# A change to a kernel

A Trainium2 kernel in Tile for eight cores. Each change is traced through the code before it is run; then its result is given, and at the end why.

## The inputs

From the reference program:

~~~python
kernel_name = 'mk_seq_preln_d1_jaxref_r4_509993'
~~~

The reference program's inputs, by name, type and shape, before any split over the cores:

~~~text
L0_attn_x: bfloat16 [4, 1024, 256]
L0_attn_qkv_w: bfloat16 [768, 256]
L0_attn_qkv_b: bfloat16 [768]
L0_attn_proj_w: bfloat16 [256, 256]
L0_attn_proj_b: bfloat16 [256]
L0_ffn_centroids: bfloat16 [8, 256]
L0_ffn_ln_g: bfloat16 [8, 256]
L0_ffn_ln_b: bfloat16 [8, 256]
L0_ffn_w1: bfloat16 [8, 1024, 256]
L0_ffn_b1: bfloat16 [8, 1024]
L0_ffn_w2: bfloat16 [8, 256, 1024]
L0_ffn_b2: bfloat16 [8, 256]
~~~

## The kernel

This version passes the check below. Parts that the changes do not touch are left out, as marked.

~~~python
import contextlib
import numpy as np
import concourse.bass as bass
import concourse.tile as tile
from concourse import mybir
from concourse.kernels.custom_comms.mesh import tile_mesh_allgather_device
from concourse.libnrt import PhysicalAddress, get_dma_mask_from_physical, logical_to_physical_core_id
BF = mybir.dt.bfloat16
F32 = mybir.dt.float32
I16 = mybir.dt.int16
ACTF = mybir.ActivationFunctionType
OP = mybir.AluOpType
AX = mybir.AxisListType
P = 128
D = 256
H = 16
S = 1024
Q = 512
E = 8
F = 1024
C = 64
WCOLS = 4360
GROUPS = [list(range(8))]
EPS = 1e-5
SHARD = ("core_a", "core_b", "hbm")
def input_shard_spec():
    return {
        "L0_attn_x": (("core_a", "core_b"), None, None),
        "L0_ffn_w1": (SHARD, None, None),
        "L0_ffn_w2": (SHARD, None, None),
        "L0_ffn_b1": (SHARD, None),
        "L0_ffn_b2": (SHARD, None),
        "L0_ffn_ln_g": (SHARD, None),
        "L0_ffn_ln_b": (SHARD, None),
    }
def _tables():
    import ml_dtypes
    bf = ml_dtypes.bfloat16
    half = 8
    freqs = 1.0 / 10000.0 ** (np.arange(half, dtype=np.float64) / half)
    pos = np.arange(S, dtype=np.float64)
    ang = pos[:, None] * freqs[None, :]
    row = np.zeros((32, S))
    row[0:8] = np.cos(ang).T
    row[8:16] = np.cos(ang).T
    row[16:24] = np.sin(ang).T
    row[24:32] = np.sin(ang).T
    csk = np.tile(row, (4, 1))
    r = np.arange(P)[:, None]
    c = np.arange(64)[None, :]
    capq = np.stack([
        np.concatenate([np.where(r <= 2 * c + p, 1.0, 0.0), csk[:, p::2]], axis=1) for p in range(2)
    ])
    perm = np.zeros((P, 256))
    for h in range(8):
        for r_ in range(16):
            perm[h * 16 + r_, h * 32 + r_] = 1.0
        for r_ in range(8):
            perm[h * 16 + 8 + r_, h * 32 + 16 + r_] = -1.0
            perm[h * 16 + r_, h * 32 + 24 + r_] = 1.0
    ident = np.eye(P)
    dup = np.zeros((P, P))
    lsel = np.zeros((P, 4))
    for j in range(4):
        lsel[32 * j + 16, j] = 1.0
        for r_ in range(32):
            dup[32 * j + r_ % 16, 32 * j + r_] = 1.0
            dup[32 * j + 16 + r_ % 16, 32 * j + r_] = 1.0
    upper = (np.arange(P)[:, None] < np.arange(P)[None, :]).astype(np.float64)
    row0 = np.zeros((P, P))
    row0[0] = 1.0
    off = np.tile(256.0 * np.arange(E), (P, 2))
    ioe = np.tile(8.0 - np.arange(E), (P, 2))
    consta = np.concatenate([ident, perm, dup], axis=1).astype(bf)
    constb = np.concatenate([upper, np.ones((P, P)), row0, lsel, off, ioe], axis=1).astype(bf)
    slots = np.tile((np.arange(E)[:, None] * 256 + np.arange(C)[None, :]).reshape(1, -1), (P, 1)).astype(np.int16)
    return dict(csk=csk.astype(bf), capq=capq.astype(bf), consta=consta, constb=constb, slots=slots)
def kernel(tc: tile.TileContext, ins: dict, outs: list) -> None:
    nc = tc.nc
    out = outs[0]
    T = {k: nc.inline_tensor(v, name="tab_" + k) for k, v in _tables().items()}
    par = nc.sync.snap(nc.sync.partition_id() % 2, min_val=0, max_val=1)
    parq = nc.tensor.snap(nc.tensor.partition_id() % 2, min_val=0, max_val=1)
    x = ins["L0_attn_x"]
    qkv_w = ins["L0_attn_qkv_w"]
    with contextlib.ExitStack() as es:
        cp = es.enter_context(tc.sbuf_pool(name="const", bufs=1))
        wk = es.enter_context(tc.sbuf_pool(name="work", bufs=2))
        pp = es.enter_context(tc.sbuf_pool(name="pexp", bufs=8))
        psS = es.enter_context(tc.psum_pool(name="psS", bufs=2))
        psO = es.enter_context(tc.psum_pool(name="psO", bufs=1))
        psM = es.enter_context(tc.psum_pool(name="psM", bufs=3))
        def sb(shape, dt, name, pool=cp, **kw):
            kw.setdefault("tag", name)
            return pool.tile(shape, dt, name=name, **kw)
        def M(shape=(P, 512), dt=F32):
            return psM.tile(list(shape), dt, name="M")
# ... lines 98 to 103 left out
        nc.sync.dma_start(out=xk[:, 0:4, :], in_=xv[:, 0:4, :])
        wq = sb([P, 6, D], BF, "wq")
        wqv = qkv_w.rearrange("(t p) d -> p t d", p=P)
        nc.scalar.dma_start(out=wq[:, 0:4, :], in_=wqv[:, 0:4, :])
        ca = sb([P, 512], BF, "ca")
        nc.sync.dma_start(out=ca[:], in_=T["consta"][:, :])
        ident, perm, dup = ca[:, 0:128], ca[:, 128:384], ca[:, 384:512]
        bq = sb([6, P], BF, "bq")
        nc.sync.dma_start(out=bq[:], in_=ins["L0_attn_qkv_b"].rearrange("(t p) -> t p", p=P))
        w1n = sb([P, 8, D], BF, "w1n")
        nc.scalar.dma_start(out=w1n[:], in_=ins["L0_ffn_w1"][0].rearrange("(t p) d -> p t d", p=P))
        gb = sb([2, D], BF, "gb")
        nc.sync.dma_start(out=gb[0:1, :], in_=ins["L0_ffn_ln_g"][:, :])
        nc.sync.dma_start(out=gb[1:2, :], in_=ins["L0_ffn_ln_b"][:, :])
        b1o = sb([8, P], BF, "b1o")
        nc.sync.dma_start(out=b1o[:], in_=ins["L0_ffn_b1"][0].rearrange("(t p) -> t p", p=P))
        csk = sb([P, S], BF, "csk")
        nc.sync.dma_start(out=csk[:, 0:512], in_=T["csk"][:, 0:512])
        capq = sb([P, 64 + Q], BF, "capq")
        nc.sync.dma_start(out=capq[:], in_=T["capq"][bass.ds(par, 1)].rearrange("o p c -> p (o c)"))
        cap, csq = capq[:, 0:64], capq[:, 64:64 + Q]
        nc.sync.dma_start(out=wq[:, 4:6, :], in_=wqv[:, 4:6, :])
        vb = sb([P, D], BF, "vb")
        nc.sync.dma_start(out=vb[:], in_=ins["L0_attn_qkv_b"][512:768].partition_broadcast(P))
        nc.sync.dma_start(out=xk[:, 4:8, :], in_=xv[:, 4:8, :])
        w2n = sb([P, 2, F], BF, "w2n")
        nc.sync.dma_start(out=w2n[:], in_=ins["L0_ffn_w2"][0].rearrange("(t p) d -> p t d", p=P))
        nc.sync.dma_start(out=csk[:, 512:1024], in_=T["csk"][:, 512:1024])
        b2o = sb([P, D], BF, "b2o")
        nc.sync.dma_start(out=b2o[:], in_=ins["L0_ffn_b2"][0].partition_broadcast(P))
        cb = sb([P, 420], BF, "cb")
        nc.sync.dma_start(out=cb[:], in_=T["constb"][:, :])
        upper, ones, row0 = cb[:, 0:128], cb[:, 128:256], cb[:, 256:384]
        lsel, off, ioe = cb[:, 384:388], cb[:, 388:404], cb[:, 404:420]
        pw = sb([P, 2, D], BF, "pw")
        nc.sync.dma_start(out=pw[:], in_=ins["L0_attn_proj_w"].rearrange("(t p) d -> p t d", p=P))
        cen = sb([E, D], BF, "cen")
        nc.sync.dma_start(out=cen[:], in_=ins["L0_ffn_centroids"][:, :])
        xq = sb([P, 4, D], BF, "xq")
        nc.sync.dma_start(
            out=xq[:].unsqueeze(2),
            in_=x[0].rearrange("(t p two) d -> p t two d", t=4, p=P, two=2)[:, :, bass.ds(par, 1), :],
        )
        pb = sb([P, D], BF, "pb")
        nc.sync.dma_start(out=pb[:], in_=ins["L0_attn_proj_b"][:].partition_broadcast(P))
        pbr = sb([2, P], BF, "pbr")
        nc.sync.dma_start(out=pbr[:], in_=ins["L0_attn_proj_b"].rearrange("(t p) -> t p", p=P))
        slots = sb([P, 512], I16, "slots")
        nc.sync.dma_start(out=slots[:], in_=T["slots"][:, :])
        v32 = sb([P, 8, H, 32], BF, "v32")
        xT = sb([P, 2, S], BF, "xT")
        xh = sb([P, 8, D], BF, "xh")
        mv = sb([P, 8, 2], F32, "mv")
        wT = sb([P, 2, 2, 512], BF, "wT")
        bT = sb([P, 6], BF, "bT")
        bias = sb([P, 2, 4], F32, "bias")
        k32 = sb([P, 4, S], BF, "k32")
        q32 = sb([P, 4, Q], BF, "q32")
        wvT = sb([P, 2, D], BF, "wvT")
        mine = sb([P, WCOLS], BF, "mine")
        every = sb([P, 8, WCOLS], BF, "every")
        w1r = sb([P, 2, F], BF, "w1r")
        gbT = sb([P, 2, 2], F32, "gbT")
        lnbT = sb([P, 2], BF, "lnbT")
        b1T = sb([P, 8], F32, "b1T")
        b1p = sb([P, 8], BF, "b1p")
        attnT = sb([P, 4, Q], BF, "attnT")
        pwp = sb([P, 2, H, 32], BF, "pwp")
        projT = sb([P, 4, 272], BF, "projT")
        xqT = sb([P, 2, Q], BF, "xqT")
        cT = sb([P, 2, 16], BF, "cT")
        pbT = sb([P, 2], BF, "pbT")
        mv2 = sb([P, 4, 2], F32, "mv2")
        hat = sb([P, 4, D], BF, "hat")
        base = sb([P, 4, D], F32, "base", tag="xk")
        alpha = sb([P, 4], F32, "alpha")
        oh = sb([P, 4, 8], BF, "oh")
        pos = sb([P, 4], F32, "pos")
        sel = sb([P, 4, 512], BF, "sel", tag="w1n")
        selT = sb([P, 2, 4, 256], BF, "selT", tag="xh")
        xg = sb([P, 2, 2, 512], BF, "xg")
        ysb = sb([P, 2, 4, D], BF, "ysb", tag="w1r")
        cep = sb([P, 4, D], BF, "cep")
        fin = sb([P, 2, 512], BF, "fin")
        allf = sb([P, 8, 2, 512], BF, "allf")
        def ln_stats(hf):
            for t in range(4 * hf, 4 * hf + 4):
                st = wk.tile([P, 6], F32, name="st")
                nc.vector.bn_stats(out=st[:], in_=xk[:, t, :])
                nc.vector.bn_aggr(out=mv[:, t, :], in_=st[:])
            r = sb([P, 4], F32, "l1_%d" % hf)
            nc.vector.tensor_scalar(out=r[:], in0=mv[:, 4 * hf:4 * hf + 4, 1], scalar1=EPS, scalar2=None, op0=OP.add)
            nc.gpsimd.tensor_tensor(out=r[:], in0=r[:], in1=mhalf[:], op=OP.pow)
            lnr[hf] = r
        lnr = {}
        def ln_xh(hf):
            r = lnr[hf]
            for tt in range(4):
                t = 4 * hf + tt
                nc.vector.tensor_scalar(out=xh[:, t, :], in0=xk[:, t, :], scalar1=mv[:, t, 0:1],
                                        scalar2=r[:, tt:tt + 1], op0=OP.subtract, op1=OP.mult)
        def ln_T(hf, d):
            ps = M((P, 512), BF)
            for tt in range(4):
                nc.tensor.transpose(out=ps[:, tt * P:(tt + 1) * P], in_=xh[:, 4 * hf + tt, d * P:(d + 1) * P],
                                    identity=ident)
            if d == 1 and hf == 0:
                nc.scalar.copy(out=xT[:, d, hf * 512:(hf + 1) * 512], in_=ps[:])
            else:
                nc.vector.tensor_copy(out=xT[:, d, hf * 512:(hf + 1) * 512], in_=ps[:])
        def qkw(qk):
            ps2 = psS.tile([P, 2, 512], F32, name="S")
            for d in range(2):
                for rt in range(2):
                    nc.tensor.matmul(out=ps2[:, d, rt * 256:(rt + 1) * 256],
                                     lhsT=wq[:, 2 * qk + rt, d * P:(d + 1) * P], rhs=perm, start=True, stop=True)
            nc.scalar.copy(out=wT[:, :, qk, :], in_=ps2[:])
        def qkbias():
            ps = M((P, 6), BF)
            nc.tensor.transpose(out=ps[:], in_=bq[:], identity=ident[0:6, 0:6])
            nc.vector.tensor_copy(out=bT[:], in_=ps[:])
            ps = M((P, 8))
            for qk in range(2):
                for g in range(4):
                    nc.tensor.matmul(out=ps[:, qk * 4 + g:qk * 4 + g + 1], lhsT=perm[:, (g % 2) * P:(g % 2 + 1) * P],
                                     rhs=bT[:, 2 * qk + g // 2:2 * qk + g // 2 + 1], start=True, stop=True)
            nc.vector.tensor_copy(out=bias[:].rearrange("p a b -> p (a b)"), in_=ps[:])
        qtmp = {}
        def do_k(hf, g):
            ps = M()
            for d in range(2):
                nc.tensor.matmul(out=ps[:], lhsT=wT[:, d, 1, g * P:(g + 1) * P],
                                 rhs=xT[:, d, hf * 512:(hf + 1) * 512], start=(d == 0), stop=(d == 1))
            nc.vector.scalar_tensor_tensor(out=k32[:, g, hf * 512:(hf + 1) * 512], in0=ps[:],
                                           scalar=bias[:, 1, g:g + 1], in1=csk[:, hf * 512:(hf + 1) * 512],
                                           op0=OP.add, op1=OP.mult)
        def do_q(hf, g):
            ps = M((P, 2, 256))
            for d in range(2):
                nc.tensor.matmul(out=ps[:, 0, :], lhsT=wT[:, d, 0, g * P:(g + 1) * P],
                                 rhs=xT[:, d, hf * 512:(hf + 1) * 512][:, bass.ds(parq, 256, 2)],
                                 start=(d == 0), stop=(d == 1))
            qt = wk.tile([P, 256], BF, name="qt")
            nc.vector.scalar_tensor_tensor(out=qt[:], in0=ps[:, 0, :], scalar=bias[:, 0, g:g + 1],
                                           in1=csq[:, hf * 256:(hf + 1) * 256], op0=OP.add, op1=OP.mult)
            qtmp[hf, g] = (ps, qt)
        def do_qdup(hf, g):
            ps, qt = qtmp.pop((hf, g))
            nc.tensor.matmul(out=ps[:, 1, :], lhsT=dup, rhs=qt[:], start=True, stop=True)
            nc.vector.tensor_copy(out=q32[:, g, hf * 256:(hf + 1) * 256], in_=ps[:, 1, :])
        def wv():
            ps = M((P, 2, D), BF)
            for d in range(2):
                for rt in range(2):
                    nc.tensor.transpose(out=ps[:, d, rt * P:(rt + 1) * P], in_=wq[:, 4 + rt, d * P:(d + 1) * P],
                                        identity=ident)
            nc.scalar.copy(out=wvT[:], in_=ps[:])
        def do_v(k2):
            ps = M((P, 2, D))
            for i in range(2):
                kt = 2 * k2 + i
                for d in range(2):
                    nc.tensor.matmul(out=ps[:, i, :], lhsT=xT[:, d, kt * P:(kt + 1) * P], rhs=wvT[:, d, :],
                                     start=(d == 0), stop=(d == 1))
            nc.vector.tensor_tensor(out=v32[:, 2 * k2:2 * k2 + 2, :, 0:16],
                                    in0=ps[:].rearrange("p i (h r) -> p i h r", r=16),
                                    in1=vb[:].rearrange("p (h r) -> p h r", r=16).unsqueeze(1).to_broadcast(
                                        [P, 2, H, 16]), op=OP.add)
        def w_small():
            ps = M((P, 12), BF)
            for d in range(2):
                nc.tensor.transpose(out=ps[:, 2 * d:2 * d + 2], in_=gb[:, d * P:(d + 1) * P], identity=ident[0:2, 0:2])
            nc.tensor.transpose(out=ps[:, 4:12], in_=b1o[:], identity=ident[0:8, 0:8])
            nc.vector.tensor_copy(out=gbT[:].rearrange("p a b -> p (a b)"), in_=ps[:, 0:4])
            nc.vector.tensor_copy(out=lnbT[:], in_=ps[:, 0:4].rearrange("p (a b) -> p a b", b=2)[:, :, 1])
            nc.vector.tensor_copy(out=b1T[:], in_=ps[:, 4:12])
        def do_w(i):
# ... lines 281 to 288 left out
            else:
                for k in range(8):
                    ft, dt = (i - 2) * 4 + k // 2, k % 2
                    nc.tensor.transpose(out=ps[:, k, :], in_=w2n[:, dt, ft * P:(ft + 1) * P], identity=ident)
                if i == 2:
                    nc.scalar.copy(out=mine[:, i * 1024:(i + 1) * 1024], in_=pf)
                else:
                    nc.vector.tensor_copy(out=mine[:, i * 1024:(i + 1) * 1024], in_=pf)
        def w_bias():
            ps = M((P, 8))
            for i in range(16):
                ft, d = i // 2, i % 2
                nc.tensor.matmul(out=ps[:, ft:ft + 1], lhsT=w1r[:, d, ft * P:(ft + 1) * P], rhs=lnbT[:, d:d + 1],
                                 start=(d == 0), stop=(d == 1))
            nc.vector.tensor_tensor(out=b1p[:], in0=ps[:], in1=b1T[:], op=OP.add)
            nc.vector.tensor_scalar(out=mine[:, 4096:4104], in0=b1p[:], scalar1=-1.0, scalar2=None, op0=OP.mult)
            ps = M((P, D))
            for ft in range(8):
                nc.tensor.matmul(out=ps[:], lhsT=b1p[:, ft:ft + 1].to_broadcast([P, P]),
                                 rhs=mine[:, 2048 + ft * 256:2048 + (ft + 1) * 256], start=(ft == 0), stop=(ft == 7))
            nc.vector.tensor_tensor(out=mine[:, 4104:4360], in0=ps[:], in1=b2o[:], op=OP.add)
        ptiles = {}
        def widths(hf, m):
            res = []
            o = 0
            for kt in (2 * m, 2 * m + 1):
                c0 = max(0, 64 * kt - 256 * hf)
                res.append((kt, c0, 256 - c0, o))
                o += 256 - c0
            return res, o
        stiles = {}
        def do_s(u):
            with tc.high_priority():
                do_s_(u)
        def do_e(u):
            with tc.high_priority():
                do_e_(u)
        def do_s_(u):
            hf, g, m, pr = u
            res, W = widths(hf, m)
            ps = psS.tile([P, 2, 512], F32, name="S")
            for kt, c0, w, o in res:
                for jj in range(2):
                    j = 2 * pr + jj
                    nc.tensor.matmul(out=ps[:, jj, o:o + w],
                                     lhsT=k32[32 * j:32 * j + 32, g, kt * P:(kt + 1) * P],
                                     rhs=q32[32 * j:32 * j + 32, g, hf * 256 + c0:hf * 256 + 256],
                                     start=True, stop=True)
            stiles[u] = ps
        def do_e_(u):
            hf, g, m, pr = u
            res, W = widths(hf, m)
            ps = stiles.pop(u)
            pt = pp.tile([P, 2, 512], BF, name="pt")
            nc.scalar.activation(out=pt[:, :, 0:W], in_=ps[:, :, 0:W], func=ACTF.Exp, scale=0.25)
            if 2 * m >= 4 * hf:
                w0 = res[0][2]
                v = pt[:, :, 0:2 * w0].rearrange("p j (b c) -> p j b c", b=2)[:, :, :, 0:64]
                nc.gpsimd.tensor_tensor(out=v, in0=v,
                                        in1=cap.unsqueeze(1).unsqueeze(1).to_broadcast([P, 2, 2, 64]), op=OP.mult)
            ptiles[u] = pt
        otiles = {}
        def do_pv(hf, g, m):
            res, W = widths(hf, m)
            if m == 0:
                otiles[hf, g] = psO.tile([P, 256], F32, name="O")
            o_ = otiles[hf, g]
            pts = [ptiles.pop((hf, g, m, pr)) for pr in range(2)]
            for kt, c0, w, o in res:
                for j in range(4):
                    nc.tensor.matmul(out=o_[32 * j:32 * j + 32, c0:256], lhsT=v32[:, kt, 4 * g + j, :],
                                     rhs=pts[j // 2][:, j % 2, o:o + w], start=(kt == 0), stop=(kt == 4 * hf + 3),
                                     skip_group_check=True)
        ntmp = {}
        def norm_a(hf, g):
            o_ = otiles.pop((hf, g))
            oa = wk.tile([P, 256], BF, name="oa", bufs=5)
            nc.vector.tensor_copy(out=oa[:], in_=o_[:])
            ntmp[hf, g] = oa
        def norm_b(hf, g):
            oa = ntmp[hf, g]
            ps = M((P, 2, 4))
            for qt in range(2):
                nc.tensor.matmul(out=ps[:, qt, :], lhsT=oa[:, qt * P:(qt + 1) * P], rhs=lsel, start=True, stop=True)
            rl = wk.tile([P, 2, 4], BF, name="rl")
            with nc.allow_low_precision("reciprocal of the softmax sum feeds a bf16 product"):
                nc.vector.reciprocal(out=rl[:], in_=ps[:])
            rx = wk.tile([P, 2, 4, 32], BF, name="rx")
            nc.vector.tensor_copy(out=rx[:], in_=rl[:].unsqueeze(3).to_broadcast([P, 2, 4, 32]))
            ntmp[hf, g] = (oa, rx)
        def norm_c(hf, g):
            oa, rx = ntmp.pop((hf, g))
            lb = M((P, 256))
            for qt in range(2):
                nc.tensor.matmul(out=lb[:, qt * P:(qt + 1) * P],
                                 lhsT=rx[:, qt].rearrange("p a b -> p (a b)"), rhs=ident, start=True, stop=True)
            nc.vector.tensor_tensor(out=attnT[:, g, hf * 256:(hf + 1) * 256], in0=oa[:], in1=lb[:], op=OP.mult)
        chl = sb([E, 2, D], BF, "chl")
        def prep_0():
            nc.gpsimd.tensor_copy(out=pwp[:, :, :, 0:16], in_=pw[:].rearrange("p t (h r) -> p t h r", r=16))
            sm = sb([E, 1], F32, "sm")
            nc.vector.tensor_reduce(out=sm[:], in_=cen[:], axis=AX.X, op=OP.add)
            nc.vector.tensor_scalar(out=sm[:], in0=sm[:], scalar1=1.0 / D, scalar2=None, op0=OP.mult)
            cc_ = sb([E, D], F32, "cc_")
            nc.vector.tensor_scalar(out=cc_[:], in0=cen[:], scalar1=sm[:], scalar2=None, op0=OP.subtract)
            nc.vector.tensor_copy(out=chl[:, 0, :], in_=cc_[:])
            nc.vector.tensor_tensor(out=chl[:, 1, :], in0=cc_[:], in1=chl[:, 0, :], op=OP.subtract)
        def prep_T(dt):
            ps = M((P, 4, P), BF)
            for g in range(4):
                nc.tensor.transpose(out=ps[:, g, :],
                                    in_=pwp[:, dt, 4 * g:4 * g + 4, :].rearrange("p a b -> p (a b)"), identity=ident)
            nc.vector.tensor_copy(out=projT[:, :, dt * P:(dt + 1) * P], in_=ps[:])
        def prep_c():
            ps = M((P, 36), BF)
            for d in range(2):
                for i in range(2):
                    nc.tensor.transpose(out=ps[:, d * 16 + i * 8:d * 16 + i * 8 + 8],
                                        in_=chl[:, i, d * P:(d + 1) * P], identity=ident[0:8, 0:8])
            nc.tensor.transpose(out=ps[:, 32:34], in_=pbr[:], identity=ident[0:2, 0:2])
            nc.vector.tensor_copy(out=cT[:].rearrange("p a b -> p (a b)"), in_=ps[:, 0:32])
            nc.vector.tensor_copy(out=pbT[:], in_=ps[:, 32:34])
        def prep_cw():
            ps = M((P, 4, 8))
            for g in range(4):
                for i in range(4):
                    dt, hl = i // 2, i % 2
                    nc.tensor.matmul(out=ps[:, g, :],
                                     lhsT=pwp[:, dt, 4 * g:4 * g + 4, :].rearrange("p a b -> p (a b)"),
                                     rhs=cT[:, dt, hl * 8:hl * 8 + 8], start=(i == 0), stop=(i == 3))
            nc.vector.tensor_copy(out=projT[:, :, 256:264], in_=ps[:])
            nc.vector.tensor_tensor(out=projT[:, :, 264:272], in0=ps[:], in1=projT[:, :, 256:264], op=OP.subtract)
        def prep_x(d):
            ps = M((P, 4, P), BF)
            for t in range(4):
                nc.tensor.transpose(out=ps[:, t, :], in_=xq[:, t, d * P:(d + 1) * P], identity=ident)
            nc.vector.tensor_copy(out=xqT[:, d, :], in_=ps[:].rearrange("p a b -> p (a b)"))
        x2ps = {}
        def proj_pre(t):
            ps = M((P, 272))
            x2ps[t] = ps
            nc.tensor.matmul(out=ps[:, 0:256], lhsT=ident, rhs=xq[:, t, :], start=True, stop=False,
                             skip_group_check=True)
            nc.tensor.matmul(out=ps[:, 0:256], lhsT=row0, rhs=pb[:], start=False, stop=False, skip_group_check=True)
            for d in range(2):
                nc.tensor.matmul(out=ps[:, 256:272], lhsT=xqT[:, d, t * P:(t + 1) * P], rhs=cT[:, d, :],
                                 start=False, stop=False, skip_group_check=True)
                nc.tensor.matmul(out=ps[:, 256:272], lhsT=pbT[:, d:d + 1].to_broadcast([P, P]), rhs=cT[:, d, :],
                                 start=False, stop=False, skip_group_check=True)
        def proj_g(t, g):
            nc.tensor.matmul(out=x2ps[t][:], lhsT=attnT[:, g, t * P:(t + 1) * P], rhs=projT[:, g, :], start=False,
                             stop=(g == 3), skip_group_check=True)
        def proj_n(t, g):
            if ("norm", 0, g) not in done:
                assert any(q[3] == ("norm", 0, g) for q in fq), g
                need(("norm", 0, g))
            proj_g(t, g)
        gt = {}
        iv = ioe.rearrange("p (t e) -> p t e", e=8)
        def gate_a(hf):
            ts = [2 * hf, 2 * hf + 1]
            aff = wk.tile([P, 2, 8], F32, name="aff")
            for i, t in enumerate(ts):
                nc.vector.tensor_reduce(out=aff[:, i, :], in_=x2ps[t][:, 256:272].rearrange("p (a e) -> p e a", a=2),
                                        axis=AX.X, op=OP.add)
            mx = wk.tile([P, 2], F32, name="mx")
            nc.vector.tensor_reduce(out=mx[:], in_=aff[:], axis=AX.X, op=OP.max)
            sc = wk.tile([P, 2, 8], F32, name="sc")
            nc.vector.tensor_tensor(out=sc[:], in0=aff[:], in1=mx[:].unsqueeze(2).to_broadcast([P, 2, 8]), op=OP.is_ge)
            nc.vector.tensor_tensor(out=sc[:], in0=sc[:], in1=iv, op=OP.mult)
            fi = wk.tile([P, 2], F32, name="fi")
            nc.vector.tensor_reduce(out=fi[:], in_=sc[:], axis=AX.X, op=OP.max)
            o2 = oh[:, 2 * hf:2 * hf + 2, :]
            nc.vector.tensor_tensor(out=o2, in0=iv, in1=fi[:].unsqueeze(2).to_broadcast([P, 2, 8]), op=OP.is_equal)
            for t in ts:
                st = wk.tile([P, 6], F32, name="st")
                nc.vector.bn_stats(out=st[:], in_=x2ps[t][:, 0:256])
                nc.vector.bn_aggr(out=mv2[:, t, :], in_=st[:])
            gt[hf] = mx
        def gate_b(hf):
            ts = [2 * hf, 2 * hf + 1]
            mx = gt.pop(hf)
            o2 = oh[:, 2 * hf:2 * hf + 2, :]
            rk = M((P, 2, 8))
            nc.tensor.matmul(out=rk[:], lhsT=ident, rhs=off.rearrange("p (t e) -> p t e", e=8), start=True, stop=False,
                             skip_group_check=True)
            nc.tensor.matmul(out=rk[:], lhsT=upper, rhs=o2, start=False, stop=False, skip_group_check=True)
            nc.tensor.matmul(out=rk[:, 1, :], lhsT=ones, rhs=oh[:, 2 * hf, :], start=False, stop=True,
                             skip_group_check=True)
            var = mv2[:, 2 * hf:2 * hf + 2, 1]
            rh = wk.tile([P, 2], F32, name="rh")
            nc.vector.tensor_scalar(out=rh[:], in0=var, scalar1=1.0 + EPS, scalar2=EPS * EPS, op0=OP.mult, op1=OP.add)
            nc.gpsimd.tensor_tensor(out=rh[:], in0=rh[:], in1=mhalf[:, 0:2], op=OP.pow)
            p8 = wk.tile([P, 2, 8], F32, name="p8")
            nc.vector.tensor_tensor(out=p8[:], in0=rk[:], in1=o2, op=OP.mult)
            nc.vector.tensor_reduce(out=pos[:, 2 * hf:2 * hf + 2], in_=p8[:], axis=AX.X, op=OP.add)
            for t in ts:
                nc.vector.tensor_scalar(out=sel[:, t, :], in0=slots[:], scalar1=pos[:, t:t + 1], scalar2=None,
                                        op0=OP.is_equal)
            for i, t in enumerate(ts):
                nc.vector.tensor_scalar(out=hat[:, t, :], in0=x2ps[t][:, 0:256], scalar1=mv2[:, t, 0:1],
                                        scalar2=rh[:, i:i + 1], op0=OP.subtract, op1=OP.mult)
            rr = wk.tile([P, 2], F32, name="rr")
            nc.vector.tensor_scalar(out=rr[:], in0=var, scalar1=EPS, scalar2=None, op0=OP.add)
            nc.gpsimd.tensor_tensor(out=rr[:], in0=rr[:], in1=mhalf[:, 0:2], op=OP.pow)
            th = wk.tile([P, 2], F32, name="th")
            nc.gpsimd.tensor_tensor(out=th[:], in0=mx[:], in1=rr[:], op=OP.mult)
            mr = wk.tile([P, 2], F32, name="mr")
            nc.gpsimd.tensor_tensor(out=mr[:], in0=mv2[:, 2 * hf:2 * hf + 2, 0], in1=rr[:], op=OP.mult)
            r1 = wk.tile([P, 2], F32, name="r1")
            nc.gpsimd.tensor_scalar(out=r1[:], in0=rr[:], scalar1=1.0, scalar2=None, op0=OP.add)
            for i, t in enumerate(ts):
                nc.vector.tensor_scalar(out=base[:, t, :], in0=x2ps[t][:, 0:256], scalar1=r1[:, i:i + 1],
                                        scalar2=mr[:, i:i + 1], op0=OP.mult, op1=OP.subtract)
            gt[hf] = th
        def gate_alpha(hf):
            th = gt.pop(hf)
            nc.scalar.activation(out=th[:], in_=th[:], func=ACTF.Tanh, scale=0.5)
            nc.gpsimd.tensor_scalar(out=alpha[:, 2 * hf:2 * hf + 2], in0=th[:], scalar1=0.5, scalar2=0.5, op0=OP.mult,
                                    op1=OP.add)
        def gather(hf, d):
            ps = M()
            for i in range(2):
                t = 2 * hf + i
                nc.tensor.matmul(out=ps[:], lhsT=hat[:, t, d * P:(d + 1) * P], rhs=sel[:, t, :],
                                 start=(i == 0), stop=(i == 1))
            if hf == 1 and d == 1:
                nc.scalar.copy(out=xg[:, hf, d, :], in_=ps[:])
            else:
                nc.vector.tensor_copy(out=xg[:, hf, d, :], in_=ps[:])
        def mkselT(hf):
            ps = psM.tile([P, 4, 256], BF, name="M")
            for pr in range(4):
                for i in range(2):
                    nc.tensor.transpose(out=ps[:, pr, i * P:(i + 1) * P],
                                        in_=sel[:, 2 * hf + i, pr * P:(pr + 1) * P], identity=ident)
            if hf == 1:
                nc.scalar.copy(out=selT[:, hf], in_=ps[:])
            else:
                nc.vector.tensor_copy(out=selT[:, hf], in_=ps[:])
        hts = {}
        def ffn1(hf, e):
            if hf == 1 and e % 2 == 0:
                ps = psS.tile([P, 8, C], F32, name="S")
            else:
                ps = M((P, 8, C))
            for f in range(8):
                for d in range(2):
                    nc.tensor.matmul(out=ps[:, f, :],
                                     lhsT=every[:, e, d * 1024 + f * P:d * 1024 + (f + 1) * P],
                                     rhs=xg[:, hf, d, e * C:(e + 1) * C], start=(d == 0), stop=(d == 1))
            ht = wk.tile([P, 8, C], BF, name="ht", bufs=4)
            nc.vector.tensor_tensor(out=ht[:], in0=ps[:],
                                    in1=every[:, e, 4096:4104].unsqueeze(2).to_broadcast([P, 8, C]), op=OP.max)
            hts[hf, e] = ht
        def ffn2(hf, pr):
            ps = psO.tile([P, D], F32, name="O") if hf == 1 else M((P, D))
            h2 = [hts.pop((hf, 2 * pr + i)) for i in range(2)]
            for f in range(8):
                for i in range(2):
                    nc.tensor.matmul(out=ps[64 * i:64 * i + 64, :], lhsT=h2[i][:, f, :],
                                     rhs=every[:, 2 * pr + i, 2048 + f * 256:2048 + (f + 1) * 256],
                                     start=(f == 0), stop=(f == 7), skip_group_check=True)
            nc.vector.tensor_tensor(out=ysb[:, hf, pr, :], in0=ps[:], in1=cep[:, pr, :], op=OP.add)
        def mkcep():
            ev = every[:, :, 4104:4360].rearrange("p (r two) d -> p two r d", two=2)
            for i in range(2):
                nc.vector.tensor_copy(out=cep[64 * i:64 * i + 64], in_=ev[64 * i:64 * i + 64, i])
        def combine(hf, i):
            t = 2 * hf + i
            ps = M((P, D))
            for pr in range(4):
                nc.tensor.matmul(out=ps[:], lhsT=selT[:, hf, pr, i * P:(i + 1) * P], rhs=ysb[:, hf, pr, :],
                                 start=(pr == 0), stop=(pr == 3))
            nc.vector.scalar_tensor_tensor(out=fin[:, hf, i * D:(i + 1) * D], in0=ps[:], scalar=alpha[:, t:t + 1],
                                           in1=base[:, t, :], op0=OP.mult, op1=OP.add)
        def store(hf):
            ov = out.rearrange("b (t q two) d -> b q two t d", t=4, q=P, two=2)
            for b in range(4):
                for p2 in range(2):
                    c = 2 * b + p2
                    src = fin[:, hf, :] if c == 0 else allf[:, c, hf, :]
                    eng = nc.sync
                    eng.dma_start(out=ov[b][:, p2, 2 * hf:2 * hf + 2, :],
                                  in_=src.rearrange("p (t d) -> p t d", t=2))
        from collections import deque
        fq = deque()
        done = set()
        def add(cost, fn, *a, tag=None):
            fq.append((cost, fn, a, tag))
        def run1():
            c, fn, a, tag = fq.popleft()
            fn(*a)
            done.add(tag)
            return c
        def pump(b):
            while fq and b > 0:
                if fq[0][1] is norm_b and fq[0][2] not in ntmp:
                    break
                if fq[0][1] is mkcep and n < 32:
                    break
                b -= run1()
        def need(tag):
            while tag not in done and fq:
                run1()
        units = [(0, g, m, pr) for g in range(4) for m in range(2) for pr in range(2)]
        units += [(1, g, m, pr) for g in range(4) for m in range(4) for pr in range(2)]
        EN = mybir.EngineType
        cc = es.enter_context(tc.collective(replica_groups=GROUPS, shared_outs=[every[:], allf[:]], sems=3))
        with tc.manual_schedule(engines={EN.PE, EN.Activation, EN.DVE, EN.Pool}):
            nc.scalar.activation(out=warm[:], in_=warm[:], func=ACTF.Exp)
            nc.gpsimd.memset(v32[:], 0.0)
            nc.gpsimd.memset(v32[:, :, :, 16:17], 1.0)
            qkw(1)
            ln_stats(0)
            qkw(0)
            qkbias()
            w_small()
            ln_xh(0)
            ln_T(0, 0)
            ln_T(0, 1)
            do_q(0, 0)
            do_k(0, 0)
            do_qdup(0, 0)
            do_w(0)
            do_s(units[0])
            do_s(units[1])
            wv()
            do_q(0, 1)
            do_k(0, 1)
            do_qdup(0, 1)
            done.add(("qk", 0, 1))
            do_v(0)
            do_v(1)
            done.add("vA")
            nc.gpsimd.memset(pwp[:], 0.0)
            ln_stats(1)
        with contextlib.nullcontext():
            def gath():
                inc = cc.remote_dma_broadcast_einops(every[:], mine[:], remote_sem=cc.sems[2],
                                                     repeat="R p f -> S p R f")
                cc.wait_inc(cc.sems[2], inc, acquire=[every[:]])
            add(.45, do_w, 1)
            add(.45, do_w, 2)
            add(.45, do_w, 3)
            add(.22, do_q, 0, 2)
            add(.45, do_k, 0, 2)
            add(.11, do_qdup, 0, 2, tag=("qk", 0, 2))
            add(.5, w_bias)
            add(.22, do_q, 0, 3)
            add(.45, do_k, 0, 3)
            add(0., ln_xh, 1)
            add(.11, do_qdup, 0, 3, tag=("qk", 0, 3))
            add(.0, gath)
            add(.22, ln_T, 1, 0)
            add(.22, ln_T, 1, 1)
            for g in range(4):
                add(.22, do_q, 1, g)
                add(.45, do_k, 1, g)
                add(.11, do_qdup, 1, g, tag=("qk", 1, g))
                if g == 0:
                    add(.3, do_v, 2)
# ... lines 651 to 664 left out
                if g == 1:
                    for t in range(2):
                        add(.3, proj_pre, t)
                        for gg in range(4):
                            add(.11, proj_g, t, gg)
                    add(.4, gate_a, 0)
                    add(.4, gate_b, 0)
                    add(0., gate_alpha, 0)
            for d in range(2):
                add(.43, gather, 0, d)
            add(.43, mkselT, 0)
            add(0., mkcep)
            for pr in range(4):
                add(.43, ffn1, 0, 2 * pr)
                if pr > 0:
                    add(.43, ffn2, 0, pr - 1)
                add(.43, ffn1, 0, 2 * pr + 1)
            add(.86, ffn2, 0, 3)
            add(.43, combine, 0, 0)
            add(.43, combine, 0, 1)
            pend = []
            def flush(k):
                while len(pend) > k:
                    hf, g, m = pend.pop(0)
                    if hf == 0 and g == 0:
                        need("vA")
                    if hf == 1 and g == 0 and m == 2:
                        need("vB")
                    do_pv(hf, g, m)
                    if m == (1 if hf == 0 else 3):
                        norm_a(hf, g)
                        if hf == 1 and g < 3:
                            i = min(1, len(fq))
                            fq.insert(i, (.1, norm_b, (hf, g), None))
                            fq.insert(min(i + 2, len(fq)), (.1, norm_c, (hf, g), ("norm", hf, g)))
            for n, u in enumerate(units):
                do_e(u)
                if n == 16:
                    flush(0)
                if n + 2 < len(units):
                    v = units[n + 2]
                    if v[2] == 0 and v[3] == 0 and v[:2] != (0, 0):
                        need(("qk", v[0], v[1]))
                    do_s(v)
                if u[3] == 1:
# ... lines 710 to 714 left out
                run1()
            for t in (2, 3):
                proj_pre(t)
                for gg in range(3):
                    proj_g(t, gg)
            norm_b(1, 3)
            norm_c(1, 3)
            for t in (2, 3):
                proj_g(t, 3)
            gate_a(1)
            gate_b(1)
            for d in range(2):
                gather(1, d)
            mkselT(1)
            gate_alpha(1)
            ffn1(1, 0)
            ffn1(1, 1)
            for pr in range(4):
                if pr < 3:
                    ffn1(1, 2 * pr + 2)
                    ffn1(1, 2 * pr + 3)
                ffn2(1, pr)
            combine(1, 0)
            combine(1, 1)
        for hf in range(2):
            for arm in tc.SwitchCoreId([EN.Pool, EN.SP], n=128):
                rank = arm.logical % 8
                if rank == 0:
                    n = 0
                    for r in range(1, 8):
                        src = logical_to_physical_core_id(arm.logical + r)
                        n += get_dma_mask_from_physical(src, arm.pa.phys).bit_count()
                    cc.wait_inc(cc.sems[hf], n, acquire=[allf[:, :, hf, :]])
                    store(hf)
                else:
                    dst = logical_to_physical_core_id(arm.logical - rank)
                    pa = PhysicalAddress.from_phys(dst)
                    cc.remote_dma(allf[:, rank, hf, :], fin[:, hf, :], remote_sem=cc.sems[hf], pid=pa.pnc,
                                  routing_id=pa.rid, dma_engine_mask=get_dma_mask_from_physical(arm.pa.phys, dst))
~~~

## The check

Each version is built for the chip and then run in the instruction-level simulator with its race detector on. The run must end, and the outputs must be finite and agree with the reference within bounds. A version can fail by a data race, a semaphore race, a deadlock, NaN or inf, wrong values, a read of memory that it has not written, or a refusal by the build. The simulator fills memory that was never written with NaN and refuses most reads of bytes that still belong to an earlier tile. Tile gives a tile its slot at its first write; tiles of one tag take their slots in the order in which the code first writes them, while other ready work may be reordered; a deadlock over slots is found when the kernel is built.

## Change 1, to the kernel above

~~~diff
--- before.py
+++ after.py
@@ -8,6 +8,7 @@
 BF = mybir.dt.bfloat16
 F32 = mybir.dt.float32
 I16 = mybir.dt.int16
+I32 = mybir.dt.int32
 ACTF = mybir.ActivationFunctionType
 OP = mybir.AluOpType
 AX = mybir.AxisListType
@@ -22,6 +23,8 @@
 WCOLS = 4360
 GROUPS = [list(range(8))]
 EPS = 1e-5
+SAFE = 4 * (70 / 72) ** 2
+OVN = C + 0.5
 SHARD = ("core_a", "core_b", "hbm")
 def input_shard_spec():
     return {
@@ -49,7 +52,7 @@
     r = np.arange(P)[:, None]
     c = np.arange(64)[None, :]
     capq = np.stack([
-        np.concatenate([np.where(r <= 2 * c + p, 1.0, 0.0), csk[:, p::2]], axis=1) for p in range(2)
+        np.concatenate([np.where(r <= 2 * c + p, 1.0, 0.0), csk[:, p::2], 2.0 * r + p], axis=1) for p in range(2)
     ])
     perm = np.zeros((P, 256))
     for h in range(8):
@@ -70,9 +73,10 @@
     row0 = np.zeros((P, P))
     row0[0] = 1.0
     off = np.tile(256.0 * np.arange(E), (P, 2))
+    hm = (np.arange(P)[:, None] // 32 == np.arange(16)[None, :] % 4).astype(np.float64)
     ioe = np.tile(8.0 - np.arange(E), (P, 2))
     consta = np.concatenate([ident, perm, dup], axis=1).astype(bf)
-    constb = np.concatenate([upper, np.ones((P, P)), row0, lsel, off, ioe], axis=1).astype(bf)
+    constb = np.concatenate([upper, np.ones((P, P)), row0, lsel, off, ioe, hm], axis=1).astype(bf)
     slots = np.tile((np.arange(E)[:, None] * 256 + np.arange(C)[None, :]).reshape(1, -1), (P, 1)).astype(np.int16)
     return dict(csk=csk.astype(bf), capq=capq.astype(bf), consta=consta, constb=constb, slots=slots)
 def kernel(tc: tile.TileContext, ins: dict, outs: list) -> None:
@@ -119,7 +123,7 @@
         nc.sync.dma_start(out=b1o[:], in_=ins["L0_ffn_b1"][0].rearrange("(t p) -> t p", p=P))
         csk = sb([P, S], BF, "csk")
         nc.sync.dma_start(out=csk[:, 0:512], in_=T["csk"][:, 0:512])
-        capq = sb([P, 64 + Q], BF, "capq")
+        capq = sb([P, 64 + Q + 1], BF, "capq")
         nc.sync.dma_start(out=capq[:], in_=T["capq"][bass.ds(par, 1)].rearrange("o p c -> p (o c)"))
         cap, csq = capq[:, 0:64], capq[:, 64:64 + Q]
         nc.sync.dma_start(out=wq[:, 4:6, :], in_=wqv[:, 4:6, :])
@@ -131,7 +135,7 @@
         nc.sync.dma_start(out=csk[:, 512:1024], in_=T["csk"][:, 512:1024])
         b2o = sb([P, D], BF, "b2o")
         nc.sync.dma_start(out=b2o[:], in_=ins["L0_ffn_b2"][0].partition_broadcast(P))
-        cb = sb([P, 420], BF, "cb")
+        cb = sb([P, 436], BF, "cb")
         nc.sync.dma_start(out=cb[:], in_=T["constb"][:, :])
         upper, ones, row0 = cb[:, 0:128], cb[:, 128:256], cb[:, 256:384]
         lsel, off, ioe = cb[:, 384:388], cb[:, 388:404], cb[:, 404:420]
@@ -186,6 +190,7 @@
         cep = sb([P, 4, D], BF, "cep")
         fin = sb([P, 2, 512], BF, "fin")
         allf = sb([P, 8, 2, 512], BF, "allf")
+        EN = mybir.EngineType
         def ln_stats(hf):
             for t in range(4 * hf, 4 * hf + 4):
                 st = wk.tile([P, 6], F32, name="st")
@@ -340,7 +345,7 @@
             res, W = widths(hf, m)
             ps = stiles.pop(u)
             pt = pp.tile([P, 2, 512], BF, name="pt")
-            nc.scalar.activation(out=pt[:, :, 0:W], in_=ps[:, :, 0:W], func=ACTF.Exp, scale=0.25)
+            nc.scalar.activation(out=pt[:, :, 0:W], in_=ps[:, :, 0:W], func=ACTF.Exp, scale=asc[:])
             if 2 * m >= 4 * hf:
                 w0 = res[0][2]
                 v = pt[:, :, 0:2 * w0].rearrange("p j (b c) -> p j b c", b=2)[:, :, :, 0:64]
@@ -571,6 +576,153 @@
                     eng = nc.sync
                     eng.dma_start(out=ov[b][:, p2, 2 * hf:2 * hf + 2, :],
                                   in_=src.rearrange("p (t d) -> p t d", t=2))
+        flags = {}
+        atf = sb([P, 1], F32, "atf")
+        asc = sb([P, 1], F32, "asc")
+        gr = sb([P, 2], F32, "gr")
+        def gram(qk):
+            ps = M((P, 4, 32))
+            for g in range(4):
+                for j in range(4):
+                    for d in range(2):
+                        w = wT[:, d, qk, g * P + 32 * j:g * P + 32 * j + 32]
+                        nc.tensor.matmul(out=ps[32 * j:32 * j + 32, g, :], lhsT=w, rhs=w, start=(d == 0),
+                                         stop=(d == 1), skip_group_check=True)
+            rs = wk.tile([P, 4], F32, name="rs")
+            nc.vector.tensor_reduce(out=rs[:], in_=ps[:], axis=AX.X, op=OP.add, apply_absolute_value=True)
+            b2 = wk.tile([P, 4], F32, name="b2")
+            nc.gpsimd.tensor_tensor(out=b2[:], in0=bias[:, qk, :], in1=bias[:, qk, :], op=OP.mult)
+            nc.gpsimd.tensor_tensor(out=rs[:], in0=rs[:], in1=b2[:], op=OP.add)
+            nc.vector.tensor_reduce(out=gr[:, qk:qk + 1], in_=rs[:], axis=AX.X, op=OP.max)
+        def gram_flag():
+            g16 = wk.tile([P, 2], BF, name="g16")
+            nc.vector.tensor_copy(out=g16[:], in_=gr[:])
+            ps = M((P, 2, P))
+            for qk in range(2):
+                nc.tensor.matmul(out=ps[:, qk, :], lhsT=g16[:, qk:qk + 1].to_broadcast([P, P]), rhs=ident, start=True,
+                                 stop=True)
+            m2 = wk.tile([P, 2], F32, name="m2")
+            nc.vector.tensor_reduce(out=m2[:], in_=ps[:], axis=AX.X, op=OP.max)
+            nc.vector.tensor_tensor(out=atf[:], in0=m2[:, 0:1], in1=m2[:, 1:2], op=OP.mult)
+            nc.vector.tensor_scalar(out=asc[:], in0=atf[:], scalar1=SAFE, scalar2=0.25, op0=OP.is_le, op1=OP.mult)
+        def check(hf):
+            ps = M((P, 8))
+            for i in range(2):
+                nc.tensor.matmul(out=ps[0:1, :], lhsT=ones[:, 0:1], rhs=oh[:, 2 * hf + i, :], start=(i == 0),
+                                 stop=(i == 1))
+            mn = wk.tile([1, 1], F32, name="mn")
+            nc.vector.tensor_reduce(out=mn[:], in_=ps[0:1, :], axis=AX.X, op=OP.max)
+            fl = wk.tile([1, 2], I32, name="fl")
+            nc.gpsimd.tensor_scalar(out=fl[:, 0:1], in0=asc[0:1, :], scalar1=0.125, scalar2=None, op0=OP.is_lt)
+            nc.gpsimd.tensor_scalar(out=fl[:, 1:2], in0=mn[:], scalar1=OVN, scalar2=None, op0=OP.is_gt)
+            nc.gpsimd.tensor_tensor(out=fl[:, 1:2], in0=fl[:, 0:1], in1=fl[:, 1:2], op=OP.add)
+            flags[hf] = fl
+        def exact_attn(hf):
+            qlim = wk.tile([P, 2], F32, name="qlim", bufs=1)
+            for i in range(2):
+                nc.vector.tensor_scalar(out=qlim[:, i:i + 1], in0=capq[:, 576:577], scalar1=256.0 * (2 * hf + i),
+                                        scalar2=None, op0=OP.add)
+            hm = wk.tile([P, 16], F32, name="hm", bufs=1)
+            nc.vector.tensor_copy(out=hm[:], in_=cb[:, 420:436])
+            sx = sb([P, S], F32, "sx", tag="xT")
+            px = sb([P, S], BF, "px", tag="csk")
+            pT = sb([P, 8, P], BF, "pT", tag="wT")
+            mk = sb([P, S], F32, "mk", tag="w2n")
+            kxa = sb([P, 1536], BF, "kxa", tag="wq")
+            kx, ao = kxa[:, 0:1024], kxa[:, 1024:1536]
+            qx = wk.tile([P, P], BF, name="qx", bufs=1)
+            vx = wk.tile([P, 8, 32], BF, name="vx", bufs=1)
+            sm4 = wk.tile([P, 4], F32, name="sm4", bufs=1)
+            with tc.For_i(0, 2) as t:
+                q0 = t * P + hf * 256
+                nc.gpsimd.iota(mk[:], pattern=[[1, S]], base=0, channel_multiplier=0,
+                               allow_small_or_imprecise_dtypes=True)
+                nc.vector.tensor_scalar(out=mk[:], in0=mk[:], scalar1=qlim[:, bass.ds(t, 1)], scalar2=-4e9,
+                                        op0=OP.is_gt, op1=OP.mult)
+                with tc.For_i(0, 16) as h:
+                    nc.vector.tensor_scalar(out=qx[:].unsqueeze(1), in0=q32[:, bass.ds(h // 4, 1), bass.ds(q0, P)],
+                                            scalar1=hm[:, bass.ds(h, 1)], scalar2=None, op0=OP.mult)
+                    nc.vector.tensor_copy(out=kx.unsqueeze(1), in_=k32[:, bass.ds(h // 4, 1), :])
+                    nc.vector.tensor_copy(out=vx[:].unsqueeze(2), in_=v32[:, :, bass.ds(h, 1), :])
+                    ps = psS.tile([P, 2, 512], F32, name="S")
+                    for c in range(2):
+                        nc.tensor.matmul(out=ps[:, c, :], lhsT=qx[:], rhs=kx[:, c * 512:(c + 1) * 512], start=True,
+                                         stop=True)
+                    nc.vector.tensor_tensor(out=sx[:], in0=ps[:].rearrange("p a b -> p (a b)"), in1=mk[:], op=OP.add)
+                    nc.vector.tensor_reduce(out=sm4[:, 0:1], in_=sx[:], axis=AX.X, op=OP.max)
+                    nc.vector.tensor_scalar(out=sm4[:, 1:2], in0=sm4[:, 0:1], scalar1=-0.25, scalar2=None,
+                                            op0=OP.mult)
+                    nc.scalar.activation(out=px[:], in_=sx[:], func=ACTF.Exp, bias=sm4[:, 1:2], scale=0.25)
+                    nc.vector.tensor_reduce(out=sm4[:, 2:3], in_=px[:], axis=AX.X, op=OP.add)
+                    nc.vector.reciprocal(out=sm4[:, 3:4], in_=sm4[:, 2:3])
+                    nc.vector.tensor_scalar(out=px[:], in0=px[:], scalar1=sm4[:, 3:4], scalar2=None, op0=OP.mult)
+                    pt_ = M((P, 8, P), BF)
+                    for kt in range(8):
+                        nc.tensor.transpose(out=pt_[:, kt, :], in_=px[:, kt * P:(kt + 1) * P], identity=ident)
+                    nc.scalar.copy(out=pT[:], in_=pt_[:])
+                    po = psO.tile([P, 32], F32, name="O")
+                    for kt in range(8):
+                        nc.tensor.matmul(out=po[:], lhsT=pT[:, kt, :], rhs=vx[:, kt, :], start=(kt == 0),
+                                         stop=(kt == 7))
+                    nc.vector.tensor_copy(out=ao[:, bass.ds(h * 32, 32)], in_=po[:])
+                pa = M((P, 4, P), BF)
+                for g in range(4):
+                    nc.tensor.transpose(out=pa[:, g, :], in_=ao[:, g * P:(g + 1) * P], identity=ident)
+                nc.vector.tensor_copy(out=attnT[:, :, bass.ds(q0, P)], in_=pa[:])
+            for t in (2 * hf, 2 * hf + 1):
+                proj_pre(t)
+                for g in range(4):
+                    proj_g(t, g)
+            gate_a(hf)
+            gate_b(hf)
+            gate_alpha(hf)
+        def exact_ffn(hf):
+            ts = (2 * hf, 2 * hf + 1)
+            hT = sb([P, 2, 256], BF, "hT", tag="wq")
+            acc = sb([P, 2, D], F32, "acc", tag="csk")
+            nc.vector.memset(acc[:], 0.0)
+            ps = M((P, 2, 256), BF)
+            for d in range(2):
+                for i, t in enumerate(ts):
+                    nc.tensor.transpose(out=ps[:, d, i * P:(i + 1) * P], in_=hat[:, t, d * P:(d + 1) * P],
+                                        identity=ident)
+            nc.vector.tensor_copy(out=hT[:], in_=ps[:])
+            hx = wk.tile([P, 256], BF, name="hx", bufs=1)
+            nb = wk.tile([P, 1], F32, name="nb", bufs=1)
+            yx = sb([P, 2, D], F32, "yx", tag="w2n")
+            ohf = wk.tile([P, 2], F32, name="ohf", bufs=1)
+            with tc.For_i(0, E) as e:
+                nc.vector.tensor_copy(out=yx[:], in_=every[:, bass.ds(e, 1), 4104:4360].to_broadcast([P, 2, D]))
+                nc.vector.tensor_copy(out=ohf[:].unsqueeze(2), in_=oh[:, ts[0]:ts[0] + 2, bass.ds(e, 1)])
+                with tc.For_i(0, 8) as f:
+                    def ev(o, w):
+                        return every[:, bass.ds(e, 1), bass.ds(o, w)].rearrange("p a b -> p (a b)")
+                    ph = M((P, 256))
+                    for d in range(2):
+                        nc.tensor.matmul(out=ph[:], lhsT=ev(f * P + d * 1024, P), rhs=hT[:, d, :], start=(d == 0),
+                                         stop=(d == 1))
+                    nc.vector.tensor_copy(out=nb[:], in_=ev(f + 4096, 1))
+                    nc.vector.tensor_scalar(out=hx[:], in0=ph[:], scalar1=nb[:], scalar2=None, op0=OP.max)
+                    py = M((P, 2, D))
+                    for i in range(2):
+                        nc.tensor.matmul(out=py[:, i, :], lhsT=hx[:, i * P:(i + 1) * P], rhs=ev(f * 256 + 2048, 256),
+                                         start=True, stop=True)
+                    nc.vector.tensor_tensor(out=yx[:], in0=yx[:], in1=py[:], op=OP.add)
+                for i in range(2):
+                    nc.vector.scalar_tensor_tensor(out=acc[:, i, :], in0=yx[:, i, :], scalar=ohf[:, i:i + 1],
+                                                   in1=acc[:, i, :], op0=OP.mult, op1=OP.add)
+            for i, t in enumerate(ts):
+                nc.vector.scalar_tensor_tensor(out=fin[:, hf, i * D:(i + 1) * D], in0=acc[:, i, :],
+                                               scalar=alpha[:, t:t + 1], in1=base[:, t, :], op0=OP.mult, op1=OP.add)
+        def guard(hf):
+            fl = flags.pop(hf)
+            ENG = [EN.PE, EN.Activation, EN.DVE, EN.Pool, EN.SP]
+            va = nc.values_load(fl[0:1, 1:2], engines=ENG, skip_runtime_bounds_check_because="only compared")
+            vs = nc.values_load(fl[0:1, 0:1], engines=ENG, skip_runtime_bounds_check_because="only compared")
+            with tc.If(va > 0):
+                with tc.If(vs > 0):
+                    exact_attn(hf)
+                exact_ffn(hf)
         from collections import deque
         fq = deque()
         done = set()
@@ -593,7 +745,6 @@
                 run1()
         units = [(0, g, m, pr) for g in range(4) for m in range(2) for pr in range(2)]
         units += [(1, g, m, pr) for g in range(4) for m in range(4) for pr in range(2)]
-        EN = mybir.EngineType
         cc = es.enter_context(tc.collective(replica_groups=GROUPS, shared_outs=[every[:], allf[:]], sems=3))
         with tc.manual_schedule(engines={EN.PE, EN.Activation, EN.DVE, EN.Pool}):
             nc.scalar.activation(out=warm[:], in_=warm[:], func=ACTF.Exp)
@@ -603,6 +754,9 @@
             ln_stats(0)
             qkw(0)
             qkbias()
+            gram(1)
+            gram(0)
+            gram_flag()
             w_small()
             ln_xh(0)
             ln_T(0, 0)
@@ -680,8 +834,10 @@
                     add(.43, ffn2, 0, pr - 1)
                 add(.43, ffn1, 0, 2 * pr + 1)
             add(.86, ffn2, 0, 3)
+            add(0., check, 0)
             add(.43, combine, 0, 0)
             add(.43, combine, 0, 1)
+            add(0., guard, 0)
             pend = []
             def flush(k):
                 while len(pend) > k:
@@ -727,6 +883,7 @@
                 gather(1, d)
             mkselT(1)
             gate_alpha(1)
+            check(1)
             ffn1(1, 0)
             ffn1(1, 1)
             for pr in range(4):
@@ -736,6 +893,7 @@
                 ffn2(1, pr)
             combine(1, 0)
             combine(1, 1)
+            guard(1)
         for hf in range(2):
             for arm in tc.SwitchCoreId([EN.Pool, EN.SP], n=128):
                 rank = arm.logical % 8
~~~

### Trace

1. Hunks in the diff's order.
   - Names `I32`, `SAFE` (4·(70/72)² = 3.78) and `OVN` (64.5).
   - `_tables`: `capq` gains a column `2.0 * r + p`; `constb` gains `hm`, 16 columns.
   - Tiles `capq` 577 wide, `cb` 436 wide; `EN` moves up.
   - `do_e_`: `scale=asc[:]` replaces 0.25.
   - New functions `gram`, `gram_flag`, `check`, `exact_attn`, `exact_ffn`, `guard`. They use tags M, S, O, and reuse xT, csk, wT, w2n, wq.
   - `gram(1)`, `gram(0)`, `gram_flag()` go after `qkbias()` in the manual schedule.
   - `check` and `guard` enter the queue `fq` for half 0 and the tail for half 1.

2. Tables. 64 + 512 + 1 = 577, so `capq[:, 576:577]` is the last column; its values reach 255, exact in bf16. `constb` is 128·3 + 4 + 16 + 16 + 16 = 436, and `cb[:, 420:436]` is `hm`. The `capq` DMA copies one whole layer of its table and the `cb` DMA a whole table, so the shapes agree.

3. `gram` on the PE. `out=ps[32 * j:32 * j + 32, g, :]` with lhsT and rhs `[128, 32]` lands on column tile j. For g=0, j=0: d=0 starts, d=1 accumulates, then j=1 goes to another quadrant. Does g=1, j=0 with start spoil g=0? The Trainium skill's PSUM page says a first matmul clears written-bits over bank × quadrant, not data. Group (0,0) is finished by then, so its sums stay. All 128 partitions × 128 columns are written by g=3, j=3, before the reduce reads them.

4. Engines of `gram`. DVE reduces PSUM into `rs`; Pool reads only `bias`, `b2` and `rs` in SBUF, so Pool touches no PSUM. DVE then takes the max into `gr[:, qk:qk + 1]`. Could the manual order close a cycle? DVE's max waits for Pool's add, which waits for DVE's earlier reduce. Pool's earlier work is two memsets and `ln_stats(0)`'s power, whose DVE input precedes. M needs one slot per call out of three, each released by a DVE read earlier in DVE's order. No cycle follows.

5. `gram_flag`: `gr` has both columns written by then. `ps[p, qk, m]` is `g16[m, qk]` through `ident`; the second start clears only bits. `asc` becomes 0.25 or 0 on all partitions, before the first `do_e`, which sits in the later loop. A scale of `[128,1]` fp32 is a legal pointer operand. With 0.25 the exponent is as before; with 0 it is exp(0)=1, finite, leaving the result to the guarded path.

6. `check(0)`: out `[1, 8]` from `ones[:, 0:1]` over two `oh` tiles, accumulated in one group. `mn` is fp32 in SBUF, so Pool may read it. `fl[:, 0:1]` and then `fl[:, 1:2]` are both written before the add and before `values_load`. `gate_a(0)` wrote `oh` earlier in `fq`.

7. Is the guarded attention right if it runs? Column q0 + r with q0 = t·128 + hf·256 is token 256·(2hf+t) + 2r + par, the value in `qlim`. `hm` keeps partitions of head h % 4, while `h // 4` picks the group. h=0 uses group 0, rows 0 to 31; h=6 uses group 1, rows 64 to 95; h=15 uses group 3, rows 96 to 127. `po` column 16 is the sum of normalised p, about 1, and `pwp` is zero there. `ao` transposes in four blocks to `attnT[:, :, ds(q0, 128)]`, the layout of `norm_c`.

8. Reused tags. `sx` is 4096 bytes, as `xT`; `px` 2048, as `csk`; `pT` 2048 in `wT`'s 4096; `mk` 4096, as `w2n`; `kxa` 3072, as `wq`. Are old readers still to come? `do_q`, `do_k`, `do_v` of half 1, `do_w` and `wv` all stand before `guard` in `fq` or in the manual part. (do_w is partly left out.) `hT`, `acc`, `yx` then follow `kxa`, `px`, `mk`, whose last uses are above. `q32`, `k32`, `v32` are complete by then.

9. `exact_ffn`: `ev(f * P + d * 1024, P)` matches `ffn1`'s weight columns; f=7, d=1 ends at 2048. `ev(f * 256 + 2048, 256)` ends at 4096, `ev(f + 4096, 1)` at 4104. `py` is 2 × 256 fp32, one bank, and each of its groups is a single matmul. `acc` is memset before its first read, and `yx` is initialised per expert.

10. Slots of M inside `exact_attn`: `x2ps` for two t plus `rk` is three, equal to `bufs=3`; `pa` has been read before. Outside, each queued M tile before `guard` has its reader queued before it too. That holds.

11. Slots of S and O are the dangerous ones. `exact_attn` writes an S tile (two slots) and an O tile (one slot). If `guard(0)` is popped by `pump` in mid-loop, `stiles` holds two units and `otiles` holds a half-accumulated O. O would be released by `norm_a`, which needs later `do_e`, which needs later S tiles, ordered after the S inside the If. As the If is scheduled as one unit, that would be a cycle.

12. When is it popped? `mkcep` is blocked while `n < 32`. Behind it stand 8 × .43 + 3 × .43 + .86 + .86 = 6.45 of cost, plus .4 of norms inserted. Sixteen pumps remain (n = 32, 33, ..., 47). A small budget per pump would empty it only around the last pump or leave it to the final draining `run1()`; a large one would empty it earlier. The budgets are in the left-out lines 710 to 714.

13. At the very end the S tiles have been read, and the remaining `do_pv` and `norm_a` of group 3 need no new S tile, so they can be placed ahead of the If. Then no cycle. Nothing printed shows an earlier pop.

14. Control flow. Both loads name all five engines, so the loop barriers inside the Ifs find every engine on the same branch. `vs` implies `va`, since flag 1 is the sum. `guard(1)` is in the tail, where `otiles` and `stiles` are empty and the earlier S and O users, `ffn1(1, e)` and `ffn2(1, pr)`, have their readers before it. `fin` is overwritten before the remote DMA or `store` reads it.

15. Low precision: every new reduce and the reciprocal write fp32 (`rs`, `gr`, `m2`, `mn`, `sm4`), unlike `rl`, so no permission is needed. New work tiles add roughly 2 KiB per partition; the total cannot be formed, as `xk` and others are left out.

16. Weighing: values, operands and tags close. The riskiest new access is the O and S tile in `exact_attn(0)`; the line favouring safety is `if fq[0][1] is mkcep and n < 32`, which with 6.45 of cost behind it pushes `guard` to the loop's end. A build deadlock over slots is the leading alternative. The forecast is a pass.

Verdict before the run: it passes the check (chance of passing: 63 in 100).

### Result

The version passed the check.

## Why change 1 passed

A near version deadlocked:

~~~text
concourse.bass_interp.DeadlockException: Deadlock detected!
Tile kx_1641 (needed by I-1628, BassTileConditionalBlock from kernel.py::722) is waiting for a slot of tag 'w1r' of pool 'const' (bufs=1); all of that tag's slots are held by ysb_194.
If the tiles on a line above must be live at the same time, raise bufs= for their tag or give some of them another tag.
Core 0, ins I-1849, InstMatmult from kernel.py::435 deadlocked waiting for instruction I-1779, InstMatmult from kernel.py::687 to start in instruction I-1849
Core 0, ins I-1849, InstMatmult from kernel.py::435 deadlocked waiting for instruction I-1820, InstMatmult from kernel.py::708 to start in instruction I-1849
[cut]
~~~

From that version to this one:

~~~diff
--- before.py
+++ after.py
@@ -629,7 +629,7 @@
             pT = sb([P, 8, P], BF, "pT", tag="wT")
             mk = sb([P, S], F32, "mk", tag="w2n")
-            ao = sb([P, 512], BF, "ao", tag="wq")
+            kxa = sb([P, 1536], BF, "kxa", tag="wq")
+            kx, ao = kxa[:, 0:1024], kxa[:, 1024:1536]
             qx = wk.tile([P, P], BF, name="qx", bufs=1)
-            kx = sb([P, S], BF, "kx", tag="w1r")
             vx = wk.tile([P, 8, 32], BF, name="vx", bufs=1)
             sm4 = wk.tile([P, 4], F32, name="sm4", bufs=1)
@@ -643,5 +643,5 @@
                     nc.vector.tensor_scalar(out=qx[:].unsqueeze(1), in0=q32[:, bass.ds(h // 4, 1), bass.ds(q0, P)],
                                             scalar1=hm[:, bass.ds(h, 1)], scalar2=None, op0=OP.mult)
-                    nc.vector.tensor_copy(out=kx[:].unsqueeze(1), in_=k32[:, bass.ds(h // 4, 1), :])
+                    nc.vector.tensor_copy(out=kx.unsqueeze(1), in_=k32[:, bass.ds(h // 4, 1), :])
                     nc.vector.tensor_copy(out=vx[:].unsqueeze(2), in_=v32[:, :, bass.ds(h, 1), :])
                     ps = psS.tile([P, 2, 512], F32, name="S")
~~~

`exact_attn` borrows slots from single-buffered tags, so each borrowed tag must have lost its last reader before the `guard(0)` conditional. The passing version puts `kx` beside `ao` in `kxa`, tag `wq`. `wq` is read by `qkw` and `wv`, both traced in the manual section, long before `add(0., guard, 0)`. The sizes fit: `wq` is 6 × 256 bf16, 3072 bytes, and `kxa` is 1536 bf16, 3072 bytes.

The near version gave `kx` the tag `w1r`, which `ysb` also uses: `ysb = sb([P, 2, 4, D], BF, "ysb", tag="w1r")`. `ysb` holds both halves. `ffn2(0, ...)` fills half 0 before `guard(0)`, but `ffn2(1, ...)` and `combine(1, ...)` use half 1 after it. The message says exactly this: `kx_1641`, needed by a `BassTileConditionalBlock`, waits for `w1r`, "held by ysb_194".

The conditional therefore needs a slot that only later code frees. That later code needs M tiles whose turn in the tag comes after those inside the conditional, so the cycle closes there. Counted from the diff's hunk headers, line 435 is the first matmul of `proj_pre`; the lines it waits for, 687 and 708, are the transpose and the `py` matmul in `exact_ffn`, inside the conditional. A conditional is scheduled as one unit, so the slot is needed whether or not the branch would be taken. The rule comes from the message and Tile's slot behaviour.

On a chip. No chip run of this version is shown, and a pass in the simulator leaves that open.

The trace in hindsight. Step 8 decided it: it asked of each borrowed tag whether old readers were still to come, and named `wv` as standing before `guard`; `qkw`, the other `wq` reader, also stands before it. 

Step 8's claim for `do_v` of half 1 leans on left-out queue lines, since of those calls only `do_v, 2` is printed. Step 12 rests on the unprinted pump budgets, and step 13's reordering of `do_pv` and `norm_a` was a guess. The pass settles that the S and O slots of `guard(0)` close no cycle in this build; it does not show which of those two reasons held. Step 16 ranked S and O riskiest, while the near version broke on a const tag.

To carry over. When code inside a conditional block borrows a `bufs=1` tag, list every reader and writer of that tag's current tile and check that none traced after the block has to wait for the block or for work behind it; a tile holding two halves stays live until the last access to either half.
